# A change to a kernel

A Trainium2 kernel in raw Bass. Each change is traced through the code before it is run; then its result is given, and at the end why.

## The inputs

From the reference program:

~~~python
kernel_name = 'mk_audio_tower_d1_tok_audfeat512_r4_428c8b'
~~~

The reference program's inputs, by name, type and shape:

~~~text
x: float32 [16, 512, 128]
L0_tok_W0: float32 [128, 1024]
L0_tok_b0: float32 [128]
L0_tok_pos0: float32 [1, 127, 128]
L0_tok_W1: float32 [128, 2048]
L0_tok_b1: float32 [128]
L0_tok_pos1: float32 [1, 63, 128]
L0_tok_W2: float32 [128, 4096]
L0_tok_b2: float32 [128]
L0_tok_pos2: float32 [1, 31, 128]
L0_tok_scale_emb: float32 [3, 128]
L0_attn_w_qkv: float32 [384, 128]
L0_attn_w_agg: float32 [128, 128]
L0_attn_b_agg: float32 [128]
L0_ffn_expert_weights: float32 [1024, 2]
L0_ffn_expert_indices: int32 [1024, 2]
L0_ffn_w1: float32 [8, 128, 512]
L0_ffn_w2: float32 [8, 512, 128]
~~~

## The kernel

This version passes the check below. Parts that the changes do not touch are left out, as marked.

~~~python
from contextlib import ExitStack
import concourse.bass as bass
from concourse import mybir
F32 = mybir.dt.float32
F32R = mybir.dt.float32r
I32 = mybir.dt.int32
U32 = mybir.dt.uint32
ALU = mybir.AluOpType
ACT = mybir.ActivationFunctionType
AX_X = mybir.AxisListType.X
P = 128
BATCH, CTX = 16, 512
# ... lines 13 to 15 left out
N = sum(N_SCALE)
# ... lines 17 to 19 left out
NE = N + 1
# ... lines 21 to 26 left out
HALF = HEADS // 2
# ... lines 28 to 31 left out
N_TILES = T_FFN * TOP_K // P + EXPERTS - 1
# ... lines 33 to 40 left out
ROW = 132
ID, WEIGHT = P, P + 1
NO_TOKEN = 4096.0
E0 = 7
ROUND_TILES = (3, 3, 3, 3, 3, 3, 3, 2)
ROUNDS = len(ROUND_TILES)
ROUND = max(ROUND_TILES)
TILES_BEFORE = [sum(ROUND_TILES[:n]) for n in range(ROUNDS + 1)]
assert TILES_BEFORE[-1] == N_TILES
# ... lines 50 to 55 left out
UNITS = (unit(0, 0, 0, 4), unit(1, 0, 0, 4), unit(2, 0, 0, 8), unit(0, 0, 4, 4), unit(1, 0, 4, 4),
# ... lines 57 to 67 left out
C_IDENT, C_TRI, C_ONES, C_IOTA = 0, P, 2 * P, 3 * P
# ... lines 69 to 72 left out
C_SEL = C_IDS + COLS
C_FREE = C_SEL + 2 * P
C_END = C_FREE + 1
# ... lines 76 to 79 left out
def steps_of(u):
    scale, g, pieces = UNITS[u]
# ... lines 82 to 86 left out
LEFT = [s for u in range(FIRST, len(UNITS)) for s in steps_of(u)]
# ... lines 88 to 100 left out
def units_for(b):
    return 1 + max(u for u, (scale, g, pieces) in enumerate(UNITS)
# ... lines 103 to 109 left out
                   if gg == g and sub in subs and phases & set(range(p0, p1)))
def build(nc, x0, x1, wt, pos, bias, wqkv, wagg, bagg, consts, ew, ei, w1, w2, z0, out):
    with ExitStack() as ctx:
        def sb(name, shape, dt=F32):
            return ctx.enter_context(nc.sbuf_tensor(name, shape, dt))
        def sem(name):
            return ctx.enter_context(nc.semaphore(name))
        x_of = (x0, x1)
        bias_sb = sb("bias_sb", [P, 6])
        comb = sb("comb", [P, N])
        wqkv_sb = sb("wqkv_sb", [P, 3, P])
        wagg_sb = sb("wagg_sb", [P, P])
        bagg_sb = sb("bagg_sb", [P, P])
        c_sb = sb("c_sb", [P, C_END])
        ident_r = sb("ident_r", [P, P], F32R)
        hT = sb("hT", [P, GROUPS, GROUP, N])
        h_sb = sb("h_sb", [P, 2, P])
        hb = sb("hb", [P, 4, 2, P])
        stats = sb("stats", [P, 2, 6])
        mv = sb("mv", [P, 2, 2])
        var_eps = sb("var_eps", [P, 2])
        rstd = sb("rstd", [P, 2])
        eps_t = sb("eps_t", [P, 2])
        mhalf_t = sb("mhalf_t", [P, 2])
        z_sb = sb("z_sb", [P, 2, P])
        zT = sb("zT", [P, N])
        qk = sb("qk", [P, 4, NE], F32R)
        pair_a = sb("pair_a", [P, 2, 2, 2, NE], F32R)
        pair_b = sb("pair_b", [P, 2, 2, 2, NE], F32R)
        q_max = sb("q_max", [P, 2, NE], F32R)
        v_aug = sb("v_aug", [P, 2, 2, HEADS, 32])
        nmax = sb("nmax", [P, 2, HALF, 32], F32R)
        probs = sb("probs", [P, 2, HALF, 2, NE])
        o_raw = sb("o_raw", [P, 2, NB, 32])
        warm = {ACT.Exp: sb("warm_exp", [P, 1]), ACT.Gelu: sb("warm_gelu", [P, 1])}
        o_tok = sb("o_tok", [P, 2, NB, 32])
        rden = sb("rden", [P, 2, NB])
        o_sb = sb("o_sb", [P, NB, 2, DH])
        o_T = sb("o_T", [P, NB * 32])
        ew_sb = sb("ew_sb", [P, FJ, TOP_K])
        idx_u = sb("idx_u", [P, N_TILES], U32)
        ids_t = sb("ids_t", [P, FJ, TOP_K])
        same = sb("same", [P, FJ])
        same_id = sb("same_id", [P, FJ])
        same_w = sb("same_w", [P, FJ])
        ei_sb = sb("ei_sb", [P, FJ, TOP_K], I32)
        ei_f = sb("ei_f", [P, COLS])
        tiles_e = sb("tiles_e", [P, EXPERTS])
        lt_t = sb("lt_t", [P, EXPERTS, EXPERTS])
        base_e = sb("base_e", [P, EXPERTS])
        end_e = sb("end_e", [P, EXPERTS])
        base_s = sb("base_s", [P, EXPERTS])
        slot_f = sb("slot_f", [P, COLS])
        slot_u = sb("slot_u", [P, COLS], U32)
# ... lines 164 to 170 stand in the diff
        var_eps2 = sb("var_eps2", [P, 2])
        rstd2 = sb("rstd2", [P, 2])
        z2 = sb("z2", [P, 2, 2, TOP_K, ROW])
        with nc.sbuf_tensor("counts", [P, 2, COLS, EXPERTS], F32) as counts, \
                nc.sbuf_tensor("onehot", [P, COLS, EXPERTS], F32) as onehot, \
                nc.sbuf_tensor("ahead0", [P, 16 + COLS, EXPERTS], F32) as ahead0, \
                nc.sbuf_tensor("ahead1", [P, 16 + COLS, EXPERTS], F32) as ahead1, \
                nc.sbuf_tensor("rank", [P, COLS, EXPERTS], F32) as rank, \
                nc.sbuf_tensor("cmp_t", [P, EXPERTS, 16], F32) as cmp_t, \
                nc.sbuf_tensor("te_t", [P, N_TILES, EXPERTS], F32) as te_t:
            pass
        ahead = (ahead0, ahead1)
        h1k = sb("h1k", [P, FFN_B, 2, P])
        h1 = sb("h1", [P, 2, 2, P])
        def x_shape(g):
            return [P, X_SUBS[g], PHASES, CTX // PHASES, GROUP // X_SUBS[g]]
        with nc.sbuf_tensor("x_raw0", x_shape(0), F32) as x_raw0, \
                nc.sbuf_tensor("x_hi0", x_shape(0), F32R) as x_hi0, \
                nc.sbuf_tensor("x_raw1", x_shape(1), F32) as x_raw1, \
                nc.sbuf_tensor("x_hi1", x_shape(1), F32R) as x_hi1, \
                nc.sbuf_tensor("w_raw", [P, TAPS, P], F32) as w_raw, \
                nc.sbuf_tensor("w_hi", [P, TAPS, P], F32R) as w_hi:
            pass
        with nc.sbuf_tensor("x_lo0", x_shape(0), F32R) as x_lo0, \
                nc.sbuf_tensor("x_gap0", x_shape(0), F32), \
                nc.sbuf_tensor("x_lo1", x_shape(1), F32R) as x_lo1, \
                nc.sbuf_tensor("x_gap1", x_shape(1), F32), \
                nc.sbuf_tensor("w_lo", [P, TAPS, P], F32R) as w_lo:
            pass
        x_raw, x_hi, x_lo = (x_raw0, x_raw1), (x_hi0, x_hi1), (x_lo0, x_lo1)
        w1_sb = sb("w1_sb", [P, EXPERTS, FFN])
        w2_sb = sb("w2_sb", [P, EXPERTS, FC, P])
        w1_now = sb("w1_now", [P, ROUND, FFN])
        w2_now = sb("w2_now", [P, ROUND, FC, P])
# ... lines 205 to 210 stand in the diff
        m_ps = ctx.enter_context(nc.psum_tensor("m_ps", [P, 3, 512], F32))
        e_ps = ctx.enter_context(nc.psum_tensor("e_ps", [P, 512], F32))
        last_probs = w1_sb[:].rearrange("p e f -> p (e f)")[:, 0:2 * HALF * 2 * NE].rearrange(
            "p (b t u n) -> p b t u n", b=2, t=HALF, u=2)
        def q_hi(b):
            return pair_a[:, b % 2, :, 0]
        def k_a(b):
            return pair_a[:, b % 2, :, 1]
        def q_lo(b):
            return pair_b[:, b % 2, :, 1]
        def k_b(b):
            return pair_b[:, b % 2, :, 0]
        def qk_ps():
            return m_ps[:, 0, 0:2 * N].rearrange("p (w n) -> p w n", w=2)
        def agg_bank(b):
            return e_ps[:, 2 * P:4 * P] if b == BATCH - 2 else m_ps[:, 0, 2 * P:4 * P]
        def pair_of(banks):
            return m_ps[:, 1:3] if banks == 2 else s_ps[:, 2 * banks:2 * banks + 2]
        z_dram = nc.dram_tensor("z_slots", (N_TILES * P, ROW), F32, kind="Internal").ap()
        rows = out.rearrange("b n d -> (b n) d")
        ident = c_sb[:, C_IDENT:C_IDENT + P]
        consts_in, small_in = sem("consts_in"), sem("small_in")
        wqkv_in, agg_in = sem("wqkv_in"), sem("agg_in")
        idx_in, ew_in = sem("idx_in"), sem("ew_in")
        x_in = [sem(f"x_in{m}") for m in range(len(X_PARTS))]
        wt_in = [sem(f"wt_in{s}") for s in range(len(WT_PARTS))]
        w1_in, w2_in = sem("w1_in"), sem("w2_in")
        zero_set, z_cleared = sem("zero_set"), sem("z_cleared")
        pads_set, psum_set = sem("pads_set"), sem("psum_set")
        consts_r = sem("consts_r")
        comb_ready = sem("comb_ready")
        w_hi_ready, w_lo_ready = sem("w_hi_ready"), sem("w_lo_ready")
        x_hi_ready, x_lo_ready = sem("x_hi_ready"), sem("x_lo_ready")
        tok_done, hT_ready = sem("tok_done"), sem("hT_ready")
        h_turned, h_ready = sem("h_turned"), sem("h_ready")
        stats_ready, mv_ready = sem("stats_ready"), sem("mv_ready")
        eps_added, rstd_ready, hb_ready = sem("eps_added"), sem("rstd_ready"), sem("hb_ready")
        z_ready, z_turned, zT_ready = sem("z_ready"), sem("z_turned"), sem("zT_ready")
        qk_done, v_done = sem("qk_done"), sem("v_done")
        qk_hi_ready, qk_lo_ready, v_ready = sem("qk_hi_ready"), sem("qk_lo_ready"), sem("v_ready")
        qk_placed = [sem(f"qk_placed{i}") for i in range(2)]
        units_set, max_in = sem("units_set"), sem("max_in")
        s1_done, max_ready = sem("s1_done"), sem("max_ready")
        max_half, max_placed, nmaxT_ready = sem("max_half"), sem("max_placed"), sem("nmaxT_ready")
        s2_done, probs_ready = sem("s2_done"), sem("probs_ready")
        pv_done, o_raw_ready, o_tok_ready = sem("pv_done"), sem("o_raw_ready"), sem("o_tok_ready")
        rden_ready, o_ready, oT_ready = sem("rden_ready"), sem("o_ready"), sem("oT_ready")
        agg_done, h1_ready = sem("agg_done"), sem("h1_ready")
        stored = [sem(f"stored{i}") for i in range(2)]
        route = sem("route")
        onehot_ready, counted, counts_ready, routed = (
            sem("onehot_ready"), sem("counted"), sem("counts_ready"), sem("routed"))
        stats2_ready, mv2_ready = sem("stats2_ready"), sem("mv2_ready")
        eps2_added, rstd2_ready, z2_ready = sem("eps2_added"), sem("rstd2_ready"), sem("z2_ready")
        z2_twice, idx_ready, slot_w_ready = sem("z2_twice"), sem("idx_ready"), sem("slot_w_ready")
        scattered = [sem(f"scattered{i}") for i in range(2)]
        zs_in, zs_turned, zsT_ready = sem("zs_in"), sem("zs_turned"), sem("zsT_ready")
        w1_ready, w2_ready, hid_done, hidT_ready = sem("w1_ready"), sem("w2_ready"), sem("hid_done"), sem("hidT_ready")
        y_done, y_ready = sem("y_done"), sem("y_ready")
        y_last = sem("y_last")
        y_out = [sem(f"y_out{i}") for i in range(2)]
        first_stored, pairs_ready = sem("first_stored"), sem("pairs_ready")
        block = ctx.enter_context(nc.Block())
        @block.sync
        def _(sp):
            def load_wt(n):
                lo, hi = WT_PARTS[n]
                sp.dma_start(w_raw[:, lo:hi], wt[:, lo:hi]).then_inc(wt_in[n], 16)
            def load_x(m):
                g, sub, p0, p1 = X_PARTS[m]
                sp.dma_start(x_raw[g][:, sub, p0:p1], x_of[g][:, sub, p0:p1]).then_inc(x_in[m], 16)
            for m in range(PHASES):
                load_x(m)
            load_wt(4)
            load_wt(5)
            load_x(4)
            load_x(5)
            for n in range(6, len(WT_PARTS)):
                load_wt(n)
            sp.dma_start(comb[:], pos).then_inc(small_in, 16)
            sp.dma_start(bias_sb[:], bias).then_inc(small_in, 16)
            sp.dma_start(ei_sb[:], ei).then_inc(idx_in, 16)
            sp.dma_start(c_sb[:], consts).then_inc(consts_in, 16)
            sp.dma_start(wqkv_sb[:].rearrange("p w n -> p (w n)"), wqkv.rearrange("p w n -> p (w n)")).then_inc(wqkv_in, 16)
            sp.dma_start(bagg_sb[:], bagg).then_inc(agg_in, 16)
            sp.dma_start(wagg_sb[:], wagg).then_inc(agg_in, 16)
            load_x(6)
            load_x(7)
            load_x(8)
            load_x(9)
            sp.dma_start(ew_sb[:], ew).then_inc(ew_in, 16)
            sp.dma_start(z_dram, z0).then_inc(z_cleared, 16)
            def load_experts(lo, hi):
                sp.wait_ge(tok_done, units_for(GROUP - 1))
                sp.dma_start(w1_sb[:, lo:hi], w1[lo:hi].rearrange("e h f -> h e f")).then_inc(w1_in, 16)
                sp.dma_start(w2_sb[:, lo:hi], w2[lo:hi].rearrange("e (c p) d -> p e c d", p=P)).then_inc(w2_in, 16)
            def place(b, pair, odd, u, parts):
                half = HALF * DH
                to, of = pair[odd:P:2, b % 2, u], qk[half * u:half * (u + 1), parts]
                sp.dma_start(to.bitcast(F32), of.bitcast(F32)).then_inc(qk_placed[b % 2], 16)
            def place_qk(b):
                sp.wait_ge(qk_hi_ready, b + 1)
                if b < 2:
                    sp.wait_ge(units_set, 2)
                else:
                    sp.wait_ge(s2_done, 2 * b - 2)
                for u in range(2):
                    place(b, pair_a, 0, u, slice(0, 2))
                sp.wait_ge(qk_lo_ready, b + 1)
                for u in range(2):
                    place(b, pair_a, 1, u, slice(0, 4, 3))
                if b:
                    for u in range(2):
                        place(b, pair_b, 0, u, slice(1, 3))
            def store_h1k(b):
                sp.wait_ge(h1_ready, b + 1)
                sp.dma_start(out[b][0:N0, :], h1k[0:N0, b, 0, :]).then_inc(first_stored, 16)
                sp.dma_start(out[b][N0:N, :], h1k[0:N1, b, 1, :]).then_inc(first_stored, 16)
            def store_h1(b):
                sp.wait_ge(h1_ready, b + 1)
                sp.dma_start(out[b][0:N0, :], h1[0:N0, b % 2, 0, :]).then_inc(stored[b % 2], 16)
                if b == BATCH - 1:
# ... lines 333 to 349 stand in the diff
                    load_experts(2 * c - 2, 2 * c)
                if n == -1:
# ... lines 352 to 357 stand in the diff
                    store_h1k(c - 1)
                if FFN_B < c < BATCH - 1:
                    store_h1(c - 1)
                elif c == BATCH:
                    store_h1(c - 2)
                    store_h1(c - 1)
            for i in range(2):
                sp.wait_ge(y_out[i], 16 * sum(ROUND_TILES[i::2]))
                sp.wait_ge(stored[i], 32 * len([b for b in range(FFN_B, BATCH) if b % 2 == i]))
        @block.gpsimd
        def _(pool):
            g = nc.gpsimd
            g.memset(zero[:], 0.0).then_inc(zero_set, 1)
            g.memset(eps_t[:], EPS)
            g.memset(mhalf_t[:], -0.5)
            g.memset(qk[:, :, N:NE].bitcast(F32), 0.0)
            g.memset(q_max[:, :, N:NE].bitcast(F32), 0.0)
            g.memset(pair_b[:].bitcast(F32), 0.0)
            g.memset(nmax[:].bitcast(F32), 0.0)
            g.memset(z2[:], 0.0)
            g.memset(o_raw[:], 1.0)
            g.memset(v_aug[:], 0.0).then_inc(pads_set, 1)
            pool.wait_ge(pads_set, 1)
            g.memset(v_aug[:, :, :, :, DH:DH + 1], 1.0).then_inc(pads_set, 1)
            def stage1(b):
                if b == 0:
                    pool.wait_ge(agg_in, 32)
                pool.wait_ge(mv_ready, b * 2 + 2)
                g.tensor_tensor(var_eps[:], mv[:, :, 1], eps_t[:], ALU.add).then_inc(eps_added, 1)
                pool.wait_ge(eps_added, b + 1)
                g.tensor_tensor(rstd[:], var_eps[:], mhalf_t[:], ALU.pow).then_inc(rstd_ready, 1)
            def keep_h(b):
                pool.wait_ge(z_ready, b * 2 + 2)
                if b > 3:
                    pool.wait_ge(h1_ready, b - 3)
                g.tensor_tensor(hb[:, b % 4], h_sb[:], bagg_sb[:].unsqueeze(1).to_broadcast([P, 2, P]),
                                ALU.add).then_inc(hb_ready, 1)
            def ffn_rstd(b):
                pool.wait_ge(mv2_ready, 2 * b + 2)
                g.tensor_tensor(var_eps2[:], mv2[:, :, 1], eps_t[:], ALU.add).then_inc(eps2_added, 1)
                pool.wait_ge(eps2_added, b + 1)
                g.tensor_tensor(rstd2[:], var_eps2[:], mhalf_t[:], ALU.pow).then_inc(rstd2_ready, 1)
            def two_rows(b):
                pool.wait_ge(z2_ready, 2 * b + 2)
                if b == 0:
                    pool.wait_ge(routed, 1)
                    pool.wait_ge(z_cleared, 16)
                    pool.wait_ge(pairs_ready, 1)
                z = z2[:, b % 2]
                g.tensor_copy(z[:, :, 1, 0:P], z[:, :, 0, 0:P]).then_inc(z2_twice, 1)
                ids = ids_t[:].rearrange("p (t b) k -> p t b k", t=2)
                g.tensor_copy(z[:, :, :, ID], ids[:, :, b, :]).then_inc(z2_twice, 1)
                weights = ew_sb[:].rearrange("p (t b) k -> p t b k", t=2)
                g.tensor_copy(z[:, :, :, WEIGHT], weights[:, :, b, :]).then_inc(z2_twice, 1)
# ... lines 412 to 427 left out
            def scatter_y(n, i):
                if not (0 <= n < ROUNDS and i < ROUND_TILES[n]):
# ... lines 430 to 432 left out
                else:
                    pool.wait_ge(y_ready, TILES_BEFORE[n] + i + 1)
                if i == 0:
                    pool.wait_ge(idx_ready, n + 1)
                if i:
                    pool.wait_ge(y_out[n % 2], 16 * (sum(ROUND_TILES[n % 2:n:2]) + i))
                elif n:
                    pool.wait_ge(y_out[(n - 1) % 2], 16 * sum(ROUND_TILES[(n - 1) % 2:n:2]))
# ... lines 441 to 443 left out
                at = TILES_BEFORE[n] + i
                g.indirect_dma_start(rows, bass.IndirectOffsetOnAxis(ap=idx_u[:, at:at + 1], axis=0),
                                     y_sb[:, n % 2, i, :], None, compute_op=ALU.add).then_inc(y_out[n % 2], 16)
            def fetch_w1(n, lo, hi):
                if not 0 <= n < ROUNDS:
                    return
                for i in range(lo, min(hi, ROUND_TILES[n])):
                    e = pool.value_load(te_i[0:1, TILES_BEFORE[n] + i:TILES_BEFORE[n] + i + 1],
                                        min_val=0, max_val=EXPERTS - 1)
                    if n:
                        pool.wait_ge(hid_done, TILES_BEFORE[n - 1] + i + 1)
                    g.tensor_copy(w1_now[:, i, :],
                                  w1_sb[:, bass.ds(e, 1), :].rearrange("p a f -> p (a f)")).then_inc(w1_ready, 1)
            def fetch_w2(n):
                if not 0 <= n < ROUNDS:
                    return
                for i in range(ROUND_TILES[n]):
                    e = pool.value_load(te_i[0:1, TILES_BEFORE[n] + i:TILES_BEFORE[n] + i + 1],
# ... lines 462 to 466 left out
            for c in range(-2, BATCH):
                n, b = c - E0, c - 2
                if n == 0:
                    pool.wait_ge(w1_in, 16 * EXPERTS // 2)
                    pool.wait_ge(tok_done, len(UNITS))
                    fetch_w1(0, 0, ROUND)
# ... lines 473 to 506 left out
                if n >= 0:
                    fetch_w1(n + 1, 2, ROUND)
# ... lines 509 to 519 left out
        def _(act):
# ... lines 521 to 550 left out
            def half_nmaxT_copy(b):
                act.wait_ge(max_placed, b + 1)
                s.copy(nmaxT[0:64], e_ps[0:64, 0:NE]).then_inc(max_half, 1)
# ... lines 554 to 559 left out
            def weigh_y(n):
# ... lines 561 to 563 left out
                if n >= 2:
                    act.wait_ge(y_out[n % 2], 16 * sum(ROUND_TILES[n % 2:n:2]))
                act.wait_ge(slot_w_ready, n + 1)
                for i in range(ROUND_TILES[n]):
                    at = TILES_BEFORE[n] + i
                    s.activation(y_sb[:, n % 2, i, :], e_ps[:, i * P:(i + 1) * P], ACT.Copy,
                                 scale=slot_w[:, at:at + 1]).then_inc(y_ready, 1)
            def last_y(i):
                n, at = ROUNDS - 1, TILES_BEFORE[ROUNDS - 1] + i
                act.wait_ge(y_done, ROUNDS)
                if i == 0:
                    act.wait_ge(y_out[n % 2], 16 * sum(ROUND_TILES[n % 2:n:2]))
                    act.wait_ge(slot_w_ready, n + 1)
                s.activation(y_sb[:, n % 2, i, :], e_ps[:, i * P:(i + 1) * P], ACT.Copy,
                             scale=slot_w[:, at:at + 1]).then_inc(y_last, 1)
# ... lines 579 to 587 left out
            def gelu(n, i):
                if not (0 <= n < ROUNDS and i < ROUND_TILES[n]):
                    return
                act.wait_ge(hid_done, TILES_BEFORE[n] + i + 1)
                s.activation(hidT[:, i].rearrange("p c s -> p (c s)"), e_ps[:] if i % 2 else m_ps[:, 1, :],
                             ACT.Gelu).then_inc(hidT_ready, 1)
            def first_zsT_copy():
                act.wait_ge(zs_turned, 1)
                m = ROUND_TILES[0]
                s.copy(zsT[:, 0:m, :].rearrange("p i s -> p (i s)"), e_ps[:, 0:m * P]).then_inc(zsT_ready, 1)
            def load_table(func):
                s.activation(warm[func][:], c_sb[:, C_ONES:C_ONES + 1], func)
# ... lines 600 to 627 left out
            for c in range(-2, BATCH):
# ... lines 629 to 655 left out
                elif 0 <= c + 1 < BATCH:
# ... lines 657 to 678 left out
        def _(dve):
            v = nc.vector
            v.memset(m_ps[:], 0.0).then_inc(psum_set, 1)
            def hT_evac(u):
                scale, g, pieces = UNITS[u]
                bank = s_ps[:, u] if u <= FIRST else e_ps
                dve.wait_ge(tok_done, u + 1)
# ... lines 686 to 712 left out
            def prepare_consts():
                dve.wait_ge(consts_in, 16)
                v.tensor_copy(ident_r[:], ident).then_inc(consts_r, 1)
# ... lines 716 to 724 left out
            def route_onehot():
                dve.wait_ge(idx_in, 16)
                link(v.tensor_copy(ei_f[:], ei_sb[:].rearrange("p j k -> p (j k)")))
                v.tensor_tensor(onehot[:], ei_f[:].unsqueeze(2).to_broadcast([P, COLS, EXPERTS]),
                                c_sb[:, C_IOTA:C_IOTA + COLS * EXPERTS].rearrange("p (c e) -> p c e", e=EXPERTS),
# ... lines 730 to 738 left out
            def route_tiles():
                total = ahead[1][:, 15 + COLS, :]
                link(v.tensor_tensor(cmp_t[:], total.unsqueeze(2).to_broadcast([P, EXPERTS, 16]),
                                     c_sb[:, C_THR:C_THR + P].rearrange("p (e m) -> p e m", m=16), ALU.is_gt))
                link(v.tensor_reduce(tiles_e[:], cmp_t[:], AX_X, ALU.add))
                link(v.tensor_tensor(lt_t[:], tiles_e[:].unsqueeze(1).to_broadcast([P, EXPERTS, EXPERTS]),
                                     c_sb[:, C_LT:C_LT + 64].rearrange("p (e f) -> p e f", f=EXPERTS), ALU.mult))
# ... lines 746 to 749 left out
            def route_pairs():
                dve.wait_ge(ew_in, 16)
                ids = c_sb[:, C_IDS:C_IDS + COLS].rearrange("p (j k) -> p j k", k=TOP_K)
# ... lines 753 to 760 left out
            def route_slots():
                link(v.tensor_tensor(rank[:], ahead[1][:, 15:15 + COLS, :], counts[:, 1], ALU.add))
                link(v.tensor_tensor(rank[:], rank[:], base_s[:].unsqueeze(1).to_broadcast([P, COLS, EXPERTS]), ALU.add))
                v.tensor_tensor(te_t[:], end_e[:].unsqueeze(1).to_broadcast([P, N_TILES, EXPERTS]),
                                c_sb[:, C_TILE:C_TILE + N_TILES * EXPERTS].rearrange("p (i e) -> p i e", e=EXPERTS),
# ... lines 766 to 787 left out
            def set_units():
                dve.wait_ge(pads_set, 1)
                for u in range(2):
                    v.tensor_copy(pair_b[:, :, u, 0, 0:N],
                                  c_sb[:, C_SEL + P * u:C_SEL + P * u + 1].unsqueeze(1).to_broadcast([P, 2, N])
# ... lines 793 to 824 left out
            def nmaxT_copy(b):
                dve.wait_ge(max_placed, b + 2)
                v.tensor_copy(nmaxT[64:P], e_ps[64:P, 0:NE]).then_inc(nmaxT_ready, 1)
# ... lines 828 to 840 left out
                v.transpose(o_T[:], o_sb[:].rearrange("p j r d -> p (j r d)")).then_inc(oT_ready, 1)
            def residual(b):
                dve.wait_ge(agg_done, b + 1)
                dve.wait_ge(hb_ready, b + 1)
                if b < FFN_B:
                    dst = h1k[:, b]
                else:
                    dst = h1[:, b % 2]
                    if b - 2 >= FFN_B:
                        dve.wait_ge(stored[b % 2], 32 * ((b - FFN_B) // 2))
                if b < BATCH - 2:
                    dve.wait_ge(v_done, b + 3)
                v.tensor_tensor(dst, agg_bank(b).rearrange("p (t d) -> p t d", t=2), hb[:, b % 4], ALU.add).then_inc(h1_ready, 1)
            def last_pads(b):
                dve.wait_ge(o_raw_ready, b)
                dve.wait_ge(probs_ready, 4 * b + 2)
                v.memset(m_ps[:, 0:2, N:32 * NB], 1.0).then_inc(pads_set, 1)
            def last_norm(b):
                for r in range(2):
                    dve.wait_ge(pv_done, b + 1 + r)
                    v.transpose(o_tok[:, r].rearrange("p j i -> p (j i)"), m_ps[:, r, 0:32 * NB]).then_inc(o_tok_ready, 1)
                    dve.wait_ge(o_tok_ready, b + 1 + r)
                    v.reciprocal(rden[:, r], o_tok[:, r, :, DH]).then_inc(rden_ready, 1)
                    dve.wait_ge(rden_ready, b + 1 + r)
                    v.tensor_tensor(o_sb[:, :, r, :], o_tok[:, r, :, 0:DH],
                                    rden[:, r].unsqueeze(2).to_broadcast([P, NB, DH]), ALU.mult).then_inc(o_ready, 1)
                dve.wait_ge(o_ready, b + 2)
                dve.wait_ge(agg_done, b)
                v.transpose(o_T[:], o_sb[:].rearrange("p j r d -> p (j r d)")).then_inc(oT_ready, 1)
            def last_residual(b):
                dve.wait_ge(stored[b % 2], 32 * ((b - FFN_B) // 2))
                for t in range(2):
                    n = TILE_N[t]
                    dve.wait_ge(agg_done, b + 1 + t)
                    v.tensor_tensor(h1[0:n, b % 2, t, :], s_ps[0:n, t, 0:P], hb[0:n, b % 4, t, :],
                                    ALU.add).then_inc(h1_ready, 1)
            def ffn_stats(b):
                dve.wait_ge(h1_ready, b + 1)
                for t in range(2):
                    v.bn_stats(stats2[:, t, :], h1k[:, b, t, :]).then_inc(stats2_ready, 1)
                dve.wait_ge(stats2_ready, 2 * b + 2)
                for t in range(2):
                    v.bn_aggr(mv2[:, t, :], stats2[:, t, :]).then_inc(mv2_ready, 1)
            def ffn_z(b):
                dve.wait_ge(rstd2_ready, b + 1)
                if b >= 2:
                    dve.wait_ge(scattered[b % 2], 16 * TOP_K * 2 * (b // 2))
                for t in range(2):
                    v.tensor_scalar(z2[:, b % 2, t, 0, 0:P], h1k[:, b, t, :], mv2[:, t, 0:1], rstd2[:, t:t + 1],
                                    ALU.subtract, ALU.mult).then_inc(z2_ready, 1)
            def zsT_evac(n):
                if not 0 <= n < ROUNDS:
                    return
                m = ROUND_TILES[n]
# ... lines 895 to 902 stand in the diff
                lo_w(m)
            lo_w(4)
            lo_w(5)
            lo_x(4)
            lo_x(5)
            for n in range(6, len(WT_PARTS)):
                lo_w(n)
            prepare_comb()
            hT_evac(0)
            prepare_consts()
            set_units()
            route_onehot()
            hT_evac(1)
            route_ahead()
            route_tiles()
            hT_evac(2)
            for c in range(-2, BATCH + 1):
                n = c - E0
                if (c - 1, 1) in UNIT_ENDS:
                    hT_evac(UNIT_ENDS[(c - 1, 1)])
                if c == BATCH - 1:
                    last_maxima(c)
                elif 0 <= c < BATCH:
                    maxima(c, 0)
                if c == 0:
                    v_copy(0)
                if 0 <= c - 2 < FFN_B:
                    ffn_z(c - 2)
                if 0 < n < ROUNDS:
# ... lines 932 to 939 stand in the diff
                    last_residual(c - 1)
                    continue
                if c == BATCH - 1:
                    nmaxT_copy(c)
                elif c >= -1:
                    qk_low(c + 1)
                    if c >= 0:
# ... lines 947 to 952 stand in the diff
                    turn(c - 1)
                if c == BATCH - 1:
                    last_pads(c)
                if c - 1 >= 0:
                    norm(c - 1)
                if n >= 0 and c + 2 < BATCH:
                    late_h_copy(c + 2)
                if c + 2 < BATCH:
                    ln_stats(c + 2)
                if c == -2:
                    route_pairs()
                if c == 0:
                    route_slots()
                if c + 2 < BATCH and n <= 0:
                    ln_z(c + 2)
                if c == -2:
                    route_ends()
                if n == 2:
                    v.tensor_copy(sel_r[:].rearrange("p u n -> p (u n)"), c_sb[:, C_SEL:C_FREE]).then_inc(consts_r, 1)
                if 0 < c + 1 < BATCH:
                    v_copy(c + 1)
                if 0 <= c - 1 < BATCH - 2:
                    residual(c - 1)
                if c + 2 < BATCH and n > 0:
                    ln_z(c + 2)
                if 0 <= c - 1 < FFN_B:
                    ffn_stats(c - 1)
        @block.tensor
        def _(pe):
            def tok(u, k, i, c):
                scale, g, pieces = UNITS[u]
                part = [n for n, (lo, hi) in enumerate(WT_PARTS) if lo == tap_at(scale, c)]
                if part and k == 0:
                    pe.wait_ge(w_hi_ready, part[0] + 1)
                if part and k == 2:
                    pe.wait_ge(w_lo_ready, part[0] + 1)
                first, n, b0, nb = pieces[i]
                st, t = PATCHES[scale] // 2, tap_at(scale, c)
                size = GROUP // X_SUBS[g]
                s0, subs = b0 // size, max(1, nb // size)
                w_part = w_lo if k == 2 else w_hi
                x_part = x_lo[g] if k == 1 else x_hi[g]
                m0, step = (first * st + c) // PHASES, st // PHASES
                at = sum(piece_cols(p) for p in pieces[:i])
                bank = s_ps[:, u] if u <= FIRST else e_ps
                ms = slice(m0, m0 + (n - 1) * step + 1, step)
                if subs == 1:
                    dst = bank[:, at:at + n * nb].rearrange("p (n b) -> p n b", n=n)
                    src = x_part[:, s0, c % PHASES, ms, :]
                else:
                    dst = bank[:, at:at + n * nb].rearrange("p (s n b) -> p s n b", s=subs, n=n)
                    src = x_part[:, s0:s0 + subs, c % PHASES, ms, :]
                at_piece = [s for s in steps_of(u) if u == 0 or s[2] == i]
                mm = pe.matmul(dst, w_part[:, t, :], src,
                               start=((u, k, i, c) == at_piece[0]), stop=((u, k, i, c) == at_piece[-1]))
                if (u, k, i, c) == steps_of(u)[-1]:
                    mm.then_inc(tok_done, 1)
            def tok_waits(u, k, i, c):
                scale, g, pieces = UNITS[u]
                taps = (c,) if u == 0 else range(PATCHES[scale])
                if k == 0:
                    if u == FIRST:
                        pe.wait_ge(counts_ready, 1)
                    elif i == 0 and u > FIRST + 1:
                        pe.wait_ge(hT_ready, u)
                    pe.wait_ge(x_hi_ready, x_parts_for(g, pieces[i], taps))
                elif k == 1:
# ... lines 1020 to 1032 left out
            def h_turn(b):
# ... lines 1034 to 1037 left out
                if 0 <= n < ROUNDS:
                    pe.wait_ge(hidT_ready, TILES_BEFORE[n] + (ROUND_TILES[n] - 1) // 2 * 2 + 1)
                h = hT[:, b // GROUP, b % GROUP]
                pe.transpose(m_ps[0:N0, 1, 0:P], h[:, 0:N0], ident)
                pe.transpose(m_ps[0:N1, 1, P:2 * P], h[:, N0:N], ident).then_inc(h_turned, 1)
            def z_turn(b):
                pe.wait_ge(z_ready, b * 2 + 2)
                pe.transpose(m_ps[:, 2, 0:N0], z_sb[0:N0, 0, :], ident[0:N0, 0:N0])
                pe.transpose(m_ps[:, 2, N0:N], z_sb[0:N1, 1, :], ident[0:N1, 0:N1]).then_inc(z_turned, 1)
            def project_qk(b):
# ... lines 1048 to 1050 left out
                elif b == 1:
                    pe.wait_ge(v_ready, 1)
                for w in range(2):
                    mm = pe.matmul(m_ps[:, 0, w * N:(w + 1) * N], wqkv_sb[:, w, :], zT[:], start=True, stop=True)
                mm.then_inc(qk_done, 1)
# ... lines 1056 to 1060 left out
            def four(dst, a, b, blk, u, start, stop, heads=range(HALF)):
                n = TILE_N[blk]
                for i, t in enumerate(heads):
                    rs = slice(32 * t, 32 * t + 32)
                    mm = pe.matmul(dst[0:n, i, u * NE:(u + 1) * NE], a[rs, u, N0 * blk:N0 * blk + n],
                                   b[rs, u, :], start=start, stop=stop)
                return mm
            def s1(b, blk):
# ... lines 1069 to 1076 left out
                for u in range(2):
                    four(s_ps, q_hi(b), k_a(b), blk, u, True, False)
                    mm = four(s_ps, q_lo(b), k_b(b), blk, u, False, True)
                mm.then_inc(s1_done, 1)
            def s1_pair(b, i):
# ... lines 1082 to 1085 left out
                elif i == 1:
                    pe.wait_ge(probs_ready, 4 * b)
                elif i == 2:
# ... lines 1089 to 1093 left out
                for u in range(2):
                    four(dst, q_hi(b), k_a(b), blk, u, True, False, heads)
                    mm = four(dst, q_lo(b), k_b(b), blk, u, False, True, heads)
                mm.then_inc(s1_done, 1)
            def place_pair(b, f):
                pe.wait_ge(max_ready, 4 * b + 2 + 2 * f)
                if f == 0:
                    pe.wait_ge(y_last, ROUND_TILES[-1])
                for blk in range(2):
                    n = TILE_N[blk]
                    w = N0 if blk == 0 else NE - N0
                    mm = pe.matmul(e_ps[64 * f:64 * f + 64, N0 * blk:N0 * blk + w],
                                   nmax[0:n, blk, 2 * f:2 * f + 2].rearrange("p t r -> p (t r)").bitcast(F32),
                                   ident[0:n, 0:w], start=True, stop=True)
                mm.then_inc(max_placed, 1)
# ... lines 1109 to 1118 left out
            def s2_pair_maxima(b, i):
# ... lines 1120 to 1126 left out
                for u in range(2):
                    for t in range(2):
                        rs = slice(32 * (2 * f + t), 32 * (2 * f + t) + 32)
                        mm = pe.matmul(dst[0:n, t, u * NE:(u + 1) * NE], sel_r[rs, u, 0:n], nmaxT[rs, :],
                                       start=False, stop=(u == 1))
                mm.then_inc(s2_done, 1)
            def place_max(b):
                pe.wait_ge(max_ready, b * 4 + 4)
                pe.wait_ge(zT_ready, b + 2)
                for blk in range(2):
                    n = TILE_N[blk]
                    w = N0 if blk == 0 else NE - N0
                    mm = pe.matmul(m_ps[:, 2, N0 * blk:N0 * blk + w], nmax[0:n, blk].rearrange("p t r -> p (t r)"),
                                   ident_r[0:n, 0:w], start=True, stop=True)
                mm.then_inc(max_placed, 1)
            def s2(b, blk):
                if blk == 0:
                    pe.wait_ge(max_ready, 4 * b + 4)
                else:
                    pe.wait_ge(probs_ready, 4 * b + 2)
                for u in range(2):
                    four(s_ps, k_a(b), q_hi(b), blk, u, u == 0, False)
                pe.wait_ge(max_in, b + 1)
                for u in range(2):
                    mm = four(s_ps, k_b(b), q_max, blk, u, False, u == 1)
                mm.then_inc(s2_done, 1)
            def pv(b, rs=range(2)):
                pe.wait_ge(probs_ready, b * 4 + 4)
                pe.wait_ge(v_ready, b + 2)
                if b:
                    pe.wait_ge(h1_ready, b)
                for r in rs:
                    for blk in range(2):
                        n = TILE_N[blk]
                        for t in range(HALF):
                            mm = pe.matmul(m_ps[32 * t:32 * t + 32, 0, r * N:(r + 1) * N],
                                           v_aug[0:n, b % 2, blk, HALF * r + t, :],
                                           probs[0:n, blk, t, r, 0:N], start=(blk == 0), stop=(blk == 1))
                if rs[-1] == 1:
                    mm.then_inc(pv_done, 1)
            def last_pv(b, blk):
                pe.wait_ge(probs_ready, b * 4 + 3 + blk)
                if blk == 0:
                    pe.wait_ge(v_ready, b + 1)
                    pe.wait_ge(pads_set, 3)
                n = TILE_N[blk]
                for r in range(2):
                    for t in range(HALF):
                        mm = pe.matmul(m_ps[32 * t:32 * t + 32, r, 0:N], v_aug[0:n, b % 2, blk, HALF * r + t, :],
                                       last_probs[0:n, blk, t, r, 0:N], start=(blk == 0), stop=(blk == 1))
                    if blk:
                        mm.then_inc(pv_done, 1)
            def aggregate(b):
                pe.wait_ge(oT_ready, b + 1)
                bank = agg_bank(b)
                if b + 1 < BATCH - 1:
                    pe.wait_ge(qk_lo_ready, b + 3)
                else:
                    pe.wait_ge(max_half, 1)
                    pe.wait_ge(nmaxT_ready, 1)
                pe.matmul(bank[0:N0, 0:P], o_T[:, 0:N0], wagg_sb[:], start=True, stop=True)
                pe.matmul(bank[0:N1, P:2 * P], o_T[:, N0:N], wagg_sb[:], start=True, stop=True).then_inc(agg_done, 1)
            def last_aggregate(b):
                pe.wait_ge(oT_ready, b + 1)
                pe.wait_ge(probs_ready, 4 * b + 4)
                pe.matmul(s_ps[0:N0, 0, 0:P], o_T[:, 0:N0], wagg_sb[:], start=True, stop=True).then_inc(agg_done, 1)
                pe.matmul(s_ps[0:N1, 1, 0:P], o_T[:, N0:N], wagg_sb[:], start=True, stop=True).then_inc(agg_done, 1)
            def zs_turn(n):
                if not 0 <= n < ROUNDS:
                    return
                pe.wait_ge(zs_in, 16 * (n + 1))
                if n:
                    pe.wait_ge(hidT_ready, TILES_BEFORE[n - 1] + 2)
                else:
# ... lines 1201 to 1207 stand in the diff
                    return
                pe.wait_ge(zsT_ready, n + 1)
                pe.wait_ge(w1_ready, TILES_BEFORE[n] + i + 1)
                if i == 0:
                    pe.wait_ge(h_ready, min(E0 + n + 2, BATCH))
                elif i == 1:
                    if n:
                        pe.wait_ge(y_ready, TILES_BEFORE[n])
                else:
                    pe.wait_ge(hidT_ready, TILES_BEFORE[n] + i - 1)
                for c in range(FC):
                    mm = pe.matmul((e_ps if i % 2 else m_ps[:, 1])[:, c * P:(c + 1) * P],
                                   w1_now[:, i, c * P:(c + 1) * P], zsT[:, i, :], start=True, stop=True)
                mm.then_inc(hid_done, 1)
            def down(n, lo, hi):
                if not 0 <= n < ROUNDS:
                    return
                for i in range(lo, min(hi, ROUND_TILES[n])):
                    pe.wait_ge(w2_ready, TILES_BEFORE[n] + i + 1)
                    if i == 0:
                        pe.wait_ge(hidT_ready, TILES_BEFORE[n + 1])
                        pe.wait_ge(zsT_ready, min(n + 2, ROUNDS))
                    for c in range(FC):
                        mm = pe.matmul(e_ps[:, i * P:(i + 1) * P], hidT[:, i, c, :],
                                       w2_now[:, i, c, :],
                                       start=(c == 0), stop=(c == FC - 1))
                    if i == ROUND_TILES[n] - 1:
                        mm.then_inc(y_done, 1)
            pe.wait_ge(zero_set, 1)
            for _ in range(FIRST_ZEROS):
                pe.matmul(e_ps[:, 0:P], zero[:], zero[:], start=True, stop=True)
            for u in range(FIRST):
                for s in steps_of(u):
                    if s[3] == 0 or u == 0:
                        tok_waits(*s)
                        if u == 2 and s[1:3] == (2, 0):
                            pe.wait_ge(consts_in, 16)
                            pe.wait_ge(onehot_ready, 1)
                            oh, cols = onehot[:].rearrange("p c e -> p (c e)"), COLS * EXPERTS
                            for i, at in enumerate((C_ONES, C_TRI)):
                                pe.matmul(s_ps[:, 3, i * cols:(i + 1) * cols], c_sb[:, at:at + P], oh,
                                          start=True, stop=True).then_inc(counted, 1)
                    tok(*s)
            pe.wait_ge(consts_r, 1)
            pe.wait_ge(psum_set, 1)
            pe.wait_ge(wqkv_in, 16)
            pe.wait_ge(agg_in, 32)
            def last_cycle(b):
                for i in range(3):
                    s1_pair(b, i)
                pv(b - 1, range(0, 1))
                s1_pair(b, 3)
                place_pair(b, 0)
# ... lines 1261 to 1276 left out
            for c in range(-2, BATCH):
# ... lines 1278 to 1325 left out
                if n < ROUNDS - 1:
                    down(n, 2, ROUND)
# ... lines 1328 to 1330 left out
def constants(np):
# ... lines 1332 to 1343 left out
    c[:, C_FREE] = FFN_B * N + np.arange(P)
# ... lines 1345 to 1354 left out
def free_slots(np):
    rows = np.zeros((N_TILES * P, ROW), np.float32)
    rows[:, ID] = NO_TOKEN
# ... lines 1358 to 1390 left out
~~~

## The check

Each version is built for the chip and then run in the instruction-level simulator with its race detector on. The run must end, and the outputs must be finite and agree with the reference within bounds. A version can fail by a data race, a semaphore race, a deadlock, NaN or inf, wrong values, a read of memory that it has not written, or a refusal by the build. The simulator fills memory that was never written with NaN and refuses most reads of bytes that still belong to an earlier tile.

## Change 1, to the kernel above

~~~diff
--- before.py
+++ after.py
@@ -164,7 +164,7 @@
         te_f = sb("te_f", [P, N_TILES])
         te_i = sb("te_i", [P, N_TILES], I32)
         zero = sb("zero", [P, P])
-        zs = sb("zs", [P, ROUND, ROW])
+        zs0 = sb("zs0", [P, ROUND, ROW])
         slot_w = sb("slot_w", [P, N_TILES])
         stats2 = sb("stats2", [P, 2, 6])
         mv2 = sb("mv2", [P, 2, 2])
@@ -205,6 +205,7 @@
         hidT = sb("hidT", [P, ROUND, FC, P])
         zsT = sb("zsT", [P, ROUND, P])
         y_sb = sb("y_sb", [P, 2, ROUND, P])
+        zs = (zs0, sb("zs1", [P, ROUND, ROW]))
         nmaxT = sb("nmaxT", [P, NE], F32R)
         sel_r = sb("sel_r", [P, 2, P], F32R)
         s_ps = ctx.enter_context(nc.psum_tensor("s_ps", [P, 4, 512], F32))
@@ -333,17 +334,17 @@
                     return
                 sp.dma_start(out[b][N0:N, :], h1[0:N1, b % 2, 1, :]).then_inc(stored[b % 2], 16)
             def load_zs(n):
-                if n:
-                    sp.wait_ge(zs_turned, n)
-                    sp.wait_ge(idx_ready, n)
-                    sp.wait_ge(slot_w_ready, n)
-                sp.dma_start(zs[:, 0:ROUND_TILES[n], :],
+                if n == 1:
+                    sp.wait_ge(tok_done, len(UNITS))
+                elif n >= 2:
+                    sp.wait_ge(zs_turned, n - 1)
+                    sp.wait_ge(idx_ready, n - 1)
+                    sp.wait_ge(slot_w_ready, n - 1)
+                sp.dma_start(zs[n % 2][:, 0:ROUND_TILES[n], :],
                              z_dram[TILES_BEFORE[n] * P:TILES_BEFORE[n + 1] * P, :].rearrange("(i p) d -> p i d", p=P)
                              ).then_inc(zs_in, 16)
             for c in range(-1, BATCH + 1):
                 n = c - E0
-                if n == 0:
-                    load_zs(1)
                 if c + 1 < BATCH:
                     place_qk(c + 1)
                 if 1 <= c <= EXPERTS // 2:
@@ -352,6 +353,7 @@
                     for i in range(2):
                         sp.wait_ge(scattered[i], 16 * TOP_K * len([b for b, t in FFN_TILES if b % 2 == i]))
                     load_zs(0)
+                    load_zs(1)
                 if 0 <= n < ROUNDS - 2:
                     load_zs(n + 2)
                 if 0 < c <= FFN_B:
@@ -895,8 +897,8 @@
                 dve.wait_ge(zs_turned, n + 1)
                 if n:
                     v.tensor_copy(zsT[:, 0:m, :].rearrange("p i s -> p (i s)"), e_ps[:, 0:m * P]).then_inc(zsT_ready, 1)
-                v.tensor_copy(slot_w[:, TILES_BEFORE[n]:TILES_BEFORE[n + 1]], zs[:, 0:m, WEIGHT]).then_inc(slot_w_ready, 1)
-                v.tensor_scalar(idx_u[:, TILES_BEFORE[n]:TILES_BEFORE[n + 1]], zs[:, 0:m, ID], c_sb[:, C_FREE:C_FREE + 1], None,
+                v.tensor_copy(slot_w[:, TILES_BEFORE[n]:TILES_BEFORE[n + 1]], zs[n % 2][:, 0:m, WEIGHT]).then_inc(slot_w_ready, 1)
+                v.tensor_scalar(idx_u[:, TILES_BEFORE[n]:TILES_BEFORE[n + 1]], zs[n % 2][:, 0:m, ID], c_sb[:, C_FREE:C_FREE + 1], None,
                                 ALU.min).then_inc(idx_ready, 1)
             for m in range(PHASES):
                 lo_x(m)
@@ -932,8 +934,6 @@
                     turn(c - 1)
                 if 0 <= c < BATCH - 1:
                     maxima(c, 1)
-                if n == 0:
-                    zsT_evac(0)
                 if c == BATCH:
                     last_norm(c - 1)
                     residual(c - 2)
@@ -947,6 +947,8 @@
                         take_max(c)
                 if (c, 0) in UNIT_ENDS:
                     hT_evac(UNIT_ENDS[(c, 0)])
+                if n == 0:
+                    zsT_evac(0)
                 if n >= 0:
                     zsT_evac(n + 1)
                 if c - 1 >= 0 and not 0 < n < ROUNDS:
@@ -1201,7 +1203,7 @@
                     pe.wait_ge(hT_ready, len(UNITS))
                     pe.wait_ge(w2_in, 16 * EXPERTS // 2)
                 for i in range(ROUND_TILES[n]):
-                    mm = pe.transpose(e_ps[:, i * P:(i + 1) * P], zs[:, i, 0:P], ident)
+                    mm = pe.transpose(e_ps[:, i * P:(i + 1) * P], zs[n % 2][:, i, 0:P], ident)
                 mm.then_inc(zs_turned, 1)
             def hidden(n, i):
                 if not (0 <= n < ROUNDS and i < ROUND_TILES[n]):
~~~

### Trace

1. The hunks in order.
 - `zs` becomes `zs0`, with the same shape [P, 3, 132] and place.
 - `zs1` is a new tensor allocated after `y_sb`. `nmaxT` and `sel_r` move up to make room for its 3·132·4 = 1584 bytes.
 - `load_zs` takes new waits: none for n = 0, `tok_done` for n = 1, and `zs_turned`, `idx_ready` and `slot_w_ready` at n-1 for n ≥ 2. It writes `zs[n % 2]` and still increments `zs_in`.
 - `load_zs(1)` leaves the SP cycle n == 0 and goes directly behind `load_zs(0)` at n == -1.
 - `zsT_evac` reads `zs[n % 2]`.
 - The DVE call `zsT_evac(0)` moves later within cycle n == 0.
 - `zs_turn` reads `zs[n % 2]`.

2. Where do the bytes of `zs1` lie? The blocks holding `x_raw0` to `w_hi` and `x_lo0` to `w_lo` are entered and left with `pass`, so tensors allocated afterwards reuse those bytes. `w1_sb`, `w2_sb`, `w1_now`, `w2_now`, `hidT`, `zsT`, `y_sb`, and now `zs1`, are stacked there. Some constants are left out. With EXPERTS = 8, FFN = 512, FC = 4 and GROUP = 8, the offset is about 16 + 16 + 6 + 6 + 6 + 1.5 + 3 = 54.5 KiB, which is inside `x_hi1` (48 to 64 KiB). The x and w region is larger than this stack on those values, so the peak need not grow.

3. Can the first write of `zs1` hit bytes still being read by the patch matmuls? `load_zs(1)` runs `sp.wait_ge(tok_done, len(UNITS))`, and the last step of each unit carries `mm.then_inc(tok_done, 1)`. Matmuls complete in program order by the Trainium skill's TensorE page. The PE waits on `x_hi_ready` (and on the low parts) before those matmuls, so the conversions precede as well. That wait covers the overlay.

4. `nmaxT` is written at c = BATCH-1 and `sel_r` at n == 2, both after the last `hT_evac`, which waits on `tok_done`. Their shift stays in dead staging bytes.

5. Reuse of a buffer, run by hand. `load_zs(2)` writes `zs0` and waits `zs_turned` ≥ 1, `idx_ready` ≥ 1 and `slot_w_ready` ≥ 1. Those are the ends of the three readers of round 0. `load_zs(5)` writes `zs1` and waits for 4, the ends of round 3. `load_zs(7)` waits for 6, the ends of round 5, and copies two tiles. The calls `load_zs(n + 2)` for n = 0 to 5 give rounds 2 to 7, so with 0 and 1 every round is loaded once. The parity agrees in `zs_turn` and `zsT_evac`.

6. Does the new SP wait on `tok_done` cause a deadlock? It stands in c = 6, after `place_qk(7)`. In the version before, DVE ran `zsT_evac(0)` in c = 7 ahead of `hT_evac(UNIT_ENDS[(c, 0)])`, and `zs_turn(0)` needs `hT_ready` at `len(UNITS)`. The last unit was therefore evacuated by the (6, 1) position, so PE finishes it without `place_qk(8)`. No cycle shows, though the PE main loop is left out.

7. Does the later `zsT_evac(0)` block anything? It now follows `maxima`, `qk_low(8)` and the hT evacuation. It reads only `zs0` and `c_sb`, and no PSUM, because `if n:` skips the copy. Its increments feed `load_zs(2)`, which SP issues after `place_qk(8)`; `place_qk(8)` needs the DVE's `qk_low(8)`, now earlier. The `tok_done` path does not need it. Nothing printed closes a loop here.

8. What does `zs_in` count? `zs_turn(n)` runs `pe.wait_ge(zs_in, 16 * (n + 1))`. In the earlier code `load_zs(1)` waited `zs_turned` ≥ 1, so PE had already passed `zs_in` ≥ 16 before the second DMA was issued. One load was in flight at a time, and each threshold could be met by one DMA only.

9. Now SP issues `load_zs(0)` (+16) and then, after a wait on `tok_done` only, `load_zs(1)` (+16). Is there any wait between them on the first DMA? `tok_done` comes from PE's patch matmuls and has no link to `zs_in`. Once all units are done the two are issued back to back, and both can be in flight.

10. PE then waits `zs_in` ≥ 16 for round 0. Both loads are SP DMAs of 128 partitions, split over 16 SDMA engines. The Trainium skill's DMA page says that completion is not FIFO per issuing engine, and that two DMAs in flight on one semaphore let the earlier threshold be met by the later one's partial increments. For example, 12 engines finished with load 0 and 4 with load 1 sum to 16 while part of `zs0` has not landed. The suspicion stands: `zs_in` ≥ 16 can be met by increments of different DMAs.

11. The same holds later. `load_zs(2)` waits `zs_turned` ≥ 1, which says round 0 was read, and does not say that load 1 has landed. `zs_turn(1)` waits `zs_in` ≥ 32, while loads 1 and 2 can both be open. The parity split of the buffers was not carried to the semaphore.

12. Does the rest of the kernel share semaphores this way? `agg_in` takes two DMAs and is waited at 32, their sum. `w1_in` is waited at 64, the sum of the four loads. `x_in` and `wt_in` have one semaphore per part. `y_out` has two by parity, and `scatter_y` waits for each DMA before the next. Printed waits on partial counts of overlapping DMAs do not appear, so `zs_in` is a new case.

13. Consequence for data: `pe.transpose(e_ps..., zs[n % 2][:, i, 0:P], ident)` may read `zs0` before its DMA lands. That is a data race flowing from the ambiguous wait, so it ranks behind it. Whether the stale read occurs depends on timing; the ambiguous wait is in the program on every schedule in which both loads are open. `z_dram` itself is safe, since the `scattered` waits stand before both loads.

14. Weighing: addresses, buffer reuse, DVE order and space hold as far as printed. The fault is two unordered DMA increments on `zs_in` against a wait for 16. The forecast is a semaphore race, met first at `zs_turn(0)` or when `load_zs(1)` increments. A data race on `zs0` is the next likeliest report.

Verdict before the run: it fails with a semaphore race (chance of passing: 8 in 100).

### Result

The version failed with a semaphore race.

~~~text
SemaphoreRace: PE (I-4119) waits for semaphore $191 zs_in >= 16, which can be met by SP (I-176) (incremented it to 16) and also by SP (I-178) (incremented it to 32): on hardware the wait may pass after either.
~~~

## Trying a fix

Step 10 found it: PE (I-4119) is the wait of `zs_turn(0)` for `zs_in` >= 16, SP (I-176) is `load_zs(0)` and SP (I-178) is `load_zs(1)`. Step 11 names the same slip in later rounds. One semaphore per buffer parity mends both.

~~~diff
--- before.py
+++ after.py
@@ -266,5 +266,6 @@
         z2_twice, idx_ready, slot_w_ready = sem("z2_twice"), sem("idx_ready"), sem("slot_w_ready")
         scattered = [sem(f"scattered{i}") for i in range(2)]
-        zs_in, zs_turned, zsT_ready = sem("zs_in"), sem("zs_turned"), sem("zsT_ready")
+        zs_in = [sem(f"zs_in{i}") for i in range(2)]
+        zs_turned, zsT_ready = sem("zs_turned"), sem("zsT_ready")
         w1_ready, w2_ready, hid_done, hidT_ready = sem("w1_ready"), sem("w2_ready"), sem("hid_done"), sem("hidT_ready")
         y_done, y_ready = sem("y_done"), sem("y_ready")
@@ -343,5 +344,5 @@
                 sp.dma_start(zs[n % 2][:, 0:ROUND_TILES[n], :],
                              z_dram[TILES_BEFORE[n] * P:TILES_BEFORE[n + 1] * P, :].rearrange("(i p) d -> p i d", p=P)
-                             ).then_inc(zs_in, 16)
+                             ).then_inc(zs_in[n % 2], 16)
             for c in range(-1, BATCH + 1):
                 n = c - E0
@@ -1197,5 +1198,5 @@
                 if not 0 <= n < ROUNDS:
                     return
-                pe.wait_ge(zs_in, 16 * (n + 1))
+                pe.wait_ge(zs_in[n % 2], 16 * (n // 2 + 1))
                 if n:
                     pe.wait_ge(hidT_ready, TILES_BEFORE[n - 1] + 2)
~~~

Loads 0, 2, 4, 6 count on one semaphore and 1, 3, 5, 7 on the other, each to 64. `load_zs(n)` waits for `zs_turned` at n-1, which follows PE's wait for load n-2, so each parity has one load open. One more semaphore is needed. A left-out use of `zs_in`, or a second fault in the overlay of `zs1` or the moved `zsT_evac(0)`, remains possible but looks unlikely. Chance of passing: 88 in 100.

The patched version passed the check.

The run confirms the pair of semaphores. The patched version passed; it was not run on a chip. It is a cure that adds no wait: each threshold of `zs_in[n % 2]` is met by one load. The two-deep loading of the change stays, at the price of one more semaphore. The printed lines show no other place to mend. No left-out use of `zs_in` stopped the build.

## Why change 1 failed

A wait for a count that is to show that DMAs have landed is safe from a further DMA's increment only where that increment is ordered after the wait or after the increments counted. The message applies the rule, and the Trainium skill's DMA page gives the ground: a DMA's engines finish independently. Before the change, `sp.wait_ge(zs_turned, n)` gave that order, because PE raises `zs_turned` after its own `zs_in` wait. A chip could be harmed too; this kernel was not run on one.

The trace in hindsight. The forecast of the trace was right. Steps 8 to 11 decided it, and they hold: for `load_zs(1)` the `tok_done` wait does not replace the `zs_turned` wait, and from `load_zs(2)` on the lower count `n - 1` leaves load n-1 open.

Step 2 took EXPERTS, FFN, FC and GROUP without their defining lines, and step 6 rested on the unseen `UNIT_ENDS` and PE loop. The later pass settles for the check that the place of `zs1`, its `tok_done` wait and the moved `zsT_evac(0)` hold.

The stale read of `zs0` in step 13 follows from the same wait. The patched version does not have it, since only load 0 can bring `zs_in[0]` to 16 before `zs_turn(0)` passes.

To carry over. When a load is double-buffered by dropping the wait that kept one DMA open at a time, check that each further increment of the completion semaphore is still ordered after the wait or after the increments that the wait counts. One semaphore per buffer, with thresholds recounted, gives this where each buffer has one load open at a time. A partial-count wait on a semaphore shared by two DMAs in flight does not say that either has landed in full.
